# A change to a kernel

A Trainium2 kernel in raw Bass for eight cores. Each change is traced through the code before it is run; then its result is given, and at the end why.

## The inputs

From the reference program:

~~~python
kernel_name = 'mk_conv_preact_d1_conv_nchw384_be76ce'
_drawn_inputs = setup_inputs
def setup_inputs(seed: int = 0):
    np.random.seed(seed)
    _w = jnp.asarray
    def _rec_inputs():
        import jax
        import jax.numpy as jnp
        _gk = jax.random.key(seed)
        x = -4.65e-05 + 0.9999 * jax.random.normal(jax.random.fold_in(_gk, 1), (2, 384, 256, 256), jnp.float32)
        return x
    x = _rec_inputs()
    def _L0_conv_setup():
        import jax, jax.numpy as jnp
        import numpy as np
        B, DIM, H, W = (2, 384, 256, 256)
        HID = DIM * 1
        P = 8
        key = jax.random.key(seed)
        k0, k1, k2, k3, k4 = jax.random.split(key, 5)
        x = jax.random.normal(k0, (B, DIM, H, W), jnp.float32)
        fft_filter = jax.random.normal(k1, (HID, P, P // 2 + 1), jnp.float32)
        w_in = jax.random.normal(k2, (HID, DIM), jnp.float32) * (1.0 / np.sqrt(DIM))
        w_dw = jax.random.normal(k3, (HID, 1, 3, 3), jnp.float32) * (1.0 / 3.0)
        w_out = jax.random.normal(k4, (DIM, HID // 2), jnp.float32) * (1.0 / np.sqrt(HID // 2))
        return {'x': x, 'fft_filter': fft_filter, 'w_in': w_in, 'w_dw': w_dw, 'w_out': w_out}
    _L0_conv_all = _L0_conv_setup()
    _L0_conv_in = {k: v for k, v in _L0_conv_all.items() if k in ('fft_filter', 'w_in', 'w_dw', 'w_out', )}
    del _L0_conv_all
    return {
        "x": x,
        "L0_conv_fft_filter": _L0_conv_in["fft_filter"],
        "L0_conv_w_in": _L0_conv_in["w_in"],
        "L0_conv_w_dw": _L0_conv_in["w_dw"],
        "L0_conv_w_out": _L0_conv_in["w_out"],
    }
def setup_inputs(seed=0):
    import zlib
    import numpy as np
    out = dict(_drawn_inputs(seed))
    spreads = {}
    factors = {}
    for name, (base, spread) in spreads.items():
        noise = np.random.default_rng([zlib.crc32(name.encode()), seed]).standard_normal(out[name].shape)
        drawn = base * np.exp(spread * noise) if base else spread * noise
        out[name] = jnp.asarray(drawn.astype(out[name].dtype))
    for name, factor in factors.items():
        out[name] = (out[name] * factor).astype(out[name].dtype)
    return out
~~~

## The kernel

This version passes the check below. Parts that the changes do not touch are left out, as marked.

~~~python
from contextlib import ExitStack
import concourse.bass as bass
from concourse import mybir
F32 = mybir.dt.float32
F32R = mybir.dt.float32r
ALU = mybir.AluOpType
ACT = mybir.ActivationFunctionType
P = 128
EDGE = 8
NB, CH, H, W = 2, 384, 256, 256
CORES = 8
SIDE = H // 2
KT = CH // P
GROUPS = 32
CPG = CH // GROUPS
EPS = 1e-5
SR = 2 * EDGE
OWN = SIDE // SR
STRIPS = OWN + 1
TW = SIDE + 2
NPAIR = 4
PARTS = SIDE // (NPAIR * EDGE)
GROUPS_X = OWN * PARTS + 2
PC = NPAIR * EDGE
MOST = NPAIR + 1
UNIT = 2
XRING = 6
STRIP_PAIRS = PARTS * NPAIR + 1
PAIRS = OWN * STRIP_PAIRS + 2 * NPAIR + 1
UNITS = -(-PAIRS // UNIT)
AHEAD = 3
BXRING = AHEAD + 2
TFRING = 2 * NPAIR + 1
LOW_BY_VECTOR = range(AHEAD, 2 * STRIP_PAIRS + NPAIR)
def rests_before(n):
    return n - len(range(LOW_BY_VECTOR.start, min(max(n, LOW_BY_VECTOR.start), LOW_BY_VECTOR.stop)))
F_BANKS, M_BANKS, O_BANKS = 3, 2, 3
EARLY = 16
BN = 512
CHUNK = 2048
NCHUNK = H * W // CHUNK
IN_PIECES = KT * NCHUNK - 2
RING = 6
HID2 = CH // 2
LO = HID2 - P
def has_more(g):
    return g % PARTS == PARTS - 1 or g == GROUPS_X - 1
def pairs_of(g):
    first = g // PARTS * STRIP_PAIRS + g % PARTS * NPAIR
    return range(first, first + NPAIR + has_more(g)) if g < GROUPS_X else range(0)
def part_of(n):
    S, q = n // STRIP_PAIRS, n % STRIP_PAIRS
    p = min(q // NPAIR, (1 if S == OWN else PARTS - 1))
    return S * PARTS + p, q - p * NPAIR
FIRST_COLS = 3 * PC // 2
WINDOWS = ([(0, 1, SR - 1, 0, FIRST_COLS), (0, 1, SR - 1, FIRST_COLS, SIDE - FIRST_COLS)]
           + [(S, 0, SR, 0, SIDE) for S in range(1, OWN - 1)]
           + [(OWN - 1, 0, SR // 2, 0, SIDE), (OWN - 1, SR // 2, SR // 2, 0, SIDE), (OWN, 0, 1, 0, SIDE)])
NW = len(WINDOWS)
TENSOR_WINDOWS = (NW - 3, NW - 2)
SUMMED_AFTER = {(NW - 3, 1): NW - 3, (NW - 3, PARTS - 1): NW - 2}
PRODUCT_LATER = {0: 1, **{w: 0 for w in range(1, NW - 3)}, NW - 3: 5}
OUT_SLOTS = {1: (5, 6, 7, 8, 9, 10, 11, 12, 12, 13, 13, 14),
             NW - 3: (3, 4, 8, 8, 13, 13, 13, 13, 18, 18, 18, 18),
             NW - 2: (8, 13, 13, 18, 18, 18), NW - 1: (8, 13, 13, 18, 18, 18), NW: (13, 18, 18)}
OUT_SLOTS.update({S: (3, 5, 6, 7, 8, 10, 11, 12, 13, 15, 15, 16) for S in range(2, NW - 3)})
def win_strip(w):
    return WINDOWS[w][0]
def win_first(w):
    return WINDOWS[w][1]
def win_rows(w):
    return WINDOWS[w][2]
def area(w):
    _, r0, nr, c0, nc = WINDOWS[w]
    return slice(r0, r0 + nr), slice(c0, c0 + nc)
def chunks(w):
    _, r0, nr, _, cols = WINDOWS[w]
    per = 512 // cols
    return [(max(r, r0), min(r + per, r0 + nr)) for r in range(r0 // per * per, r0 + nr, per)]
def out_products(w, p, i):
    if not 0 <= w < NW:
        return []
    every = [(m, n) for m in range(KT) for n in range(len(chunks(w)))]
    slots = OUT_SLOTS[w + 1]
    if len(every) != len(slots):
        slots = [slots[j * len(slots) // len(every)] for j in range(len(every))]
    return [job for job, slot in zip(every, slots) if slot == p * MOST + i]
def products_before(w):
    return sum(KT * len(chunks(v)) for v in range(w))
def there_before(w):
    def meet(v):
        return all(a.start < b.stop and b.start < a.stop for a, b in zip(area(v), area(w)))
    return max([v + 1 for v in range(w) if meet(v)], default=0)
def half_rows(w, h):
    mid = win_rows(w) // 2
    return slice(0, mid) if h == 0 else slice(mid, win_rows(w))
def bank_jobs(S, p):
    g = S * PARTS + p
    inverses = [("t", S, p, k) for k in range(KT)] if g < GROUPS_X else []
    inverses += [("right", S)] if g < GROUPS_X and has_more(g) else []
    slots = [[] for _ in range(MOST)]
    few = len(pairs_of(g + 1)) < NPAIR
    for i, name in enumerate(inverses):
        slots[1 if few or S == 0 else min(i, 2)].append(name)
    for i in range(MOST):
        slots[i] += [("y", S - 1, m, c) for m, c in out_products(S - 1, p, i)]
    return slots
COLUMNS = {"t": 4 * 3, "right": 5, "y": 20}
PAIR_COLUMNS = 40
def tensor_share(S, p, i):
    work, until = 0, 0
    for v in range(PARTS):
        pairs = pairs_of(S * PARTS + v + 1)
        for n in range(len(pairs)):
            work += PAIR_COLUMNS
            if (v, n) == (p, i):
                until = work
            work += sum(COLUMNS[job[0]] for job in bank_jobs(S, v)[n])
        work += sum(COLUMNS[job[0]] for jobs in bank_jobs(S, v)[len(pairs):] for job in jobs)
        if (v, len(pairs)) == (p, i):
            until = work
    return until / work
def _bank_uses():
    use, n = {}, 0
    for S in range(NW + 1):
        for p in range(PARTS):
            names = sum(bank_jobs(S, p), [])
            if (S, p) in SUMMED_AFTER:
                w = SUMMED_AFTER[S, p]
                names += [("taps", w, c) for c in range(len(chunks(w)))]
            for name in names:
                use[name] = n
                n += 1
    return use
USE = _bank_uses()
DMA_TAPS = {2: ((0, 1), (0, -1)), 0: ((0, 1), (0, -1))}
DMA_WINDOWS = range(2, NW - 3)
SUM_IN = {2: 0, 0: 1}
TMPS = 2
LATE = range(1, NW - 3)
def dma_taps(tile, w):
    return DMA_TAPS.get(tile, ()) if w in DMA_WINDOWS else ()
def dma_before(w):
    return sum(v < w for v in DMA_WINDOWS)
def products_made(w, tile, i):
    return 4 * dma_before(w) + list(DMA_TAPS).index(tile) * 2 + i + 1
def vector_first(w):
    return 2 if 2 <= w < NW - 3 else 0
def vector_taps(tile, w):
    if tile == 1 and w in TENSOR_WINDOWS:
        return 0
    return (9 if tile == vector_first(w) else 8) - len(dma_taps(tile, w))
def centers_before(tile, w):
    return sum(tile != vector_first(v) and not (tile == 1 and v in TENSOR_WINDOWS) for v in range(w))
def taps_before(tile, w):
    return sum(vector_taps(tile, v) for v in range(w))
def conv_kernel(nc, x_all, x_px, x_own, w_in, w_out, w_dw, filt, dft, dft_t, select, group_mean, diag, out):
    with ExitStack() as ctx:
        def sb(name, shape, dt=F32):
            return ctx.enter_context(nc.sbuf_tensor(name, shape, dt))
        def sem(name):
            return ctx.enter_context(nc.semaphore(name))
        t_buf = sb("t_buf", [P, 2, KT, SR + 2, TW])
        acc = sb("acc", [P, KT, SR, SIDE])
# ... lines 165 to 184 left out
        taps = sb("taps", [P, KT, 10])
# ... lines 186 to 199 left out
        ps = ctx.enter_context(nc.psum_tensor("ps", [P, 8, 512], F32))
# ... lines 201 to 224 left out
        emptied = sem("emptied")
# ... lines 226 to 232 left out
        summed = sem("summed")
        tap = [sem(f"tap{k}") for k in range(KT)]
        gelu_ready = sem("gelu_ready")
        g_ready = sem("g_ready")
        g1_ready = sem("g1_ready")
        g2_ready = sem("g2_ready")
        w_done = sem("w_done")
# ... lines 240 to 244 left out
        def wait(eng, s, value):
            if value > 0:
                eng.wait_ge(s, value)
        def t_whole(S):
            return USE["right", S] + 1
# ... lines 250 to 262 left out
        def tap_diag(tap):
            return xt[:].rearrange("p u q c -> p (u q c)")[:, tap * P:(tap + 1) * P]
        def tmp_of(w, k, i):
            return tmp[:, SUM_IN[k] if i == 0 else 1 - SUM_IN[k], area(w)[0]]
        def gelu2(w):
            rows, cols = area(w)
            if w == 0:
                return tmp[P - LO:P, 0, rows, cols]
            return t_buf[P - LO:P, win_strip(w) % 2, 2, rows, 1 + cols.start:1 + cols.stop]
        def t_there(w):
            return USE["t", 0, 1, KT - 1] + 1 if w == 0 else t_whole(win_strip(w))
        y_last = xt[:, XRING - 1, UNIT - 1].rearrange("p (m c) -> p m c", m=KT)
        def y_of(w, m):
            if w == NW - 1:
                return y_last[:, m:m + 1]
            rows, cols = area(w)
            if w == NW - 2:
                return tmp[:, m // 2, SR // 2 * (m % 2):SR // 2 * (m % 2 + 1)]
            return y[:, m, rows, cols]
        def own(x, w, m):
            first, cols = win_strip(w) * SR - 1 + win_first(w), area(w)[1]
            return x[m, :, first:first + win_rows(w), cols]
        def bank(use):
            return ps[:, F_BANKS + M_BANKS + use % O_BANKS]
        def dft_bank(n):
            return ps[:, n % F_BANKS, 0:CH]
        def mix_bank(n):
            return ps[:, F_BANKS + n % M_BANKS, 0:CH]
        def t_bank(S, p, k):
            cols = PC if S < OWN else 2 * PC
            rows = SR if S < OWN else 1
            return bank(USE["t", S, p, k])[:, 0:rows * cols].rearrange("p (r c) -> p r c", c=cols)
        block = ctx.enter_context(nc.Block())
        @block.sync
        def _(sp):
# ... lines 298 to 306 left out
            def load(u):
                if u >= UNITS:
                    return
                if u >= XRING:
                    sp.wait_ge(b_done, (u - XRING + 1) * UNIT)
                pairs = min(UNIT, PAIRS - u * UNIT)
                sp.dma_start(xt[:, u % XRING, 0:pairs].rearrange("p q c -> p (q c)"), x_px[u, :, 0:pairs * CH]
                             ).then_inc(xt_in[u % XRING], 16)
            def store(w, m):
                if not 0 <= w < NW:
                    return
                if w >= NW - 2:
                    sp.wait_ge(emptied, USE["y", w, m, len(chunks(w)) - 1] + 1)
                elif w == NW - 3:
                    sp.wait_ge(late_res_in[m], 16)
                else:
                    sp.wait_ge(res_in[m], (w + 1) * 16)
                sp.dma_start(own(out, w, m), y_of(w, m)).then_inc(stored[m] if w < NW - 3 else late_stored, 16)
            def load_late_x():
                sp.wait_ge(gelu_ready, (NW - 3) * 2)
                sp.wait_ge(b_done, PAIRS)
                for w in (NW - 2, NW - 1):
                    for m in range(KT):
                        sp.dma_start(y_of(w, m), own(x_own, w, m)).then_inc(late_x_in, 16)
            for n in range(KT * NCHUNK):
# ... lines 332 to 335 left out
                if n < IN_PIECES:
                    sp.dma_start(ring[:, n % RING],
                                 x_all[n // NCHUNK, n % NCHUNK]).then_inc(chunk_in[n % RING], 16)
                    continue
                for i in range(CHUNK // BN):
                    piece = slice(i * BN, (i + 1) * BN)
                    sp.dma_start(ring[:, n % RING, piece], x_all[n // NCHUNK, n % NCHUNK, :, piece]
                                 ).then_inc(piece_in[n - IN_PIECES][i], 16)
            for u in range(2, XRING):
                load(u)
            u = XRING
            for S in range(NW + 1):
                for p in range(PARTS):
                    pairs = pairs_of(S * PARTS + p + 1)
                    while u < UNITS and pairs and (u - XRING + 1) * UNIT <= pairs[-1] + 1 + AHEAD:
                        load(u)
                        u += 1
                    if p < 2:
                        store(S - 2, p + 1)
                        if (S, p) == (NW - 3, 1):
                            load_late_x()
                    elif p == 2:
                        store(S - 1, 0)
            store(NW - 1, 1)
            store(NW - 1, 2)
            for m in range(KT):
                sp.wait_ge(stored[m], (NW - 3) * 16)
            sp.wait_ge(late_stored, 3 * KT * 16)
        @block.gpsimd
        def _(pool):
            nc.gpsimd.memset(wo2_lo[0:P - LO].bitcast(F32), 0.0).then_inc(wo2_padded, 1)
            pool.wait_ge(stat_ready, KT)
            nc.gpsimd.memset(t_buf[:, :, :, :, 0:1], 0.0).then_inc(zeroed, 1)
            nc.gpsimd.memset(t_buf[:, 0, :, 1, 1:TW], 0.0).then_inc(zeroed, 1)
            nc.gpsimd.memset(pool_s[:], 0.0).then_inc(pool_step, 1)
            def add_x(w, m):
                if not 0 <= w < NW - 2:
                    return
                pool.wait_ge(emptied, USE["y", w, m, len(chunks(w)) - 1] + 1)
                pool.dma_start(y_of(w, m), own(x_own, w, m), accum_op=ALU.add
                               ).then_inc(res_in[m] if w < NW - 3 else late_res_in[m], 16)
            fences = [0]
            def fence():
                fences[0] += 1
                pool.wait_ge(pool_step, fences[0])
                nc.gpsimd.tensor_tensor(pool_s[:, 1:2], pool_s[:, 0:1], pool_s[:, 0:1], ALU.add).then_inc(pool_step, 1)
            def add_pair(w, k):
                if not dma_taps(k, w):
                    return
                pool.wait_ge(tmp_ready, products_made(w, k, 1))
                fence()
                pool.dma_start(tmp_of(w, k, 0), tmp_of(w, k, 1), accum_op=ALU.add).then_inc(pair_in[k], 16)
            def add_taps(w, k):
                if not dma_taps(k, w):
                    return
                pool.wait_ge(tap[k], taps_before(k, w + 1))
                pool.wait_ge(pair_in[k], dma_before(w + 1) * 16)
                fence()
                pool.dma_start(acc[:, k, *area(w)], tmp_of(w, k, 0), accum_op=ALU.add).then_inc(tap_in[k], 16)
            for S in range(NW + 1):
                add_pair(S, 2)
                add_taps(S, 2)
                add_x(S - 1, 0)
                add_pair(S, 0)
                add_taps(S, 0)
                add_x(S - 1, 1)
                add_x(S - 1, 2)
        @block.tensor
        def _(pe):
            pe.wait_ge(set_in, 176)
            nc.tensor.matmul(ps[:, 7, 0:CH], sel_s, filt_s, start=True, stop=True).then_inc(filter_made, 1)
            def group_sum(n, bank):
                pe.wait_ge(gs, (1, 6)[n])
                nc.tensor.matmul(ps[:, bank, 0:1], gmean_s, gst[:, (0, 3)[n]:(1, 4)[n]],
                                 start=True, stop=True).then_inc(gp, 1)
            def mean_share(bank):
                pe.wait_ge(gs, 13)
                for k in range(KT):
                    for c in range(KT):
                        mm = nc.tensor.matmul(ps[:, bank, k:k + 1], wi[:, c, k * P:(k + 1) * P], gst[:, 11:12],
                                              start=(c == 0), stop=(c == KT - 1))
                mm.then_inc(gp, 1)
            def forward(n):
                if n >= PAIRS:
                    return
                u, q = divmod(n, UNIT)
                if q == 0:
                    pe.wait_ge(xt_in[u % XRING], (u // XRING + 1) * 16)
                wait(pe, lo_ready, n - F_BANKS + 1)
                for k in range(KT):
                    mm = nc.tensor.matmul(dft_bank(n)[:, k * P:(k + 1) * P],
                                          xt[:, u % XRING, q, k * P:(k + 1) * P], dft_s[:],
                                          start=(k == 0), stop=(k == KT - 1))
                mm.then_inc(b_done, 1)
            def rest(n):
                if n >= PAIRS or n in LOW_BY_VECTOR:
                    return
                if n == 0:
                    pe.wait_ge(diag_ready, 1)
                pe.wait_ge(bx_ready, n + 1)
                nc.tensor.matmul(dft_bank(n), minus_one[:], bx_hi[:, n % BXRING], start=False, stop=True,
                                 skip_group_check=True).then_inc(rest_done, 1)
            def mix(n):
                pe.wait_ge(lo_ready, n + 1)
                wait(pe, tf_ready, n - M_BANKS + 1)
                for k in range(KT):
                    hi = bx_hi[:, n % BXRING, k * P:(k + 1) * P]
                    lo = bx_lo[:, n % BXRING, k * P:(k + 1) * P]
                    if n == 0:
                        pe.wait_ge(wi_split, 2 * (k + 1))
                    nc.tensor.matmul(mix_bank(n), hi, wi_hi[:, k], start=(k == 0), stop=False)
                    nc.tensor.matmul(mix_bank(n), hi, wi_lo[:, k], start=False, stop=False)
                    mm = nc.tensor.matmul(mix_bank(n), lo, wi_hi[:, k], start=False, stop=(k == KT - 1))
                mm.then_inc(a_done, 1)
            def through_mixing(n):
                forward(n + AHEAD)
                mix(n)
                rest(n + AHEAD - 1)
            by_patch = dftt_s[:].rearrange("f (a r c) -> f a r c", a=2, c=EDGE)
            def inverse(S, p, k):
# ... lines 456 to 462 left out
                use = USE["t", S, p, k]
                wait(pe, emptied, use - O_BANKS + 1)
                for q in range(NPAIR):
                    o = t_bank(S, p, k)
# ... lines 467 to 475 left out
            def inverse_right(S):
                use = USE["right", S]
                pairs = pairs_of(min((S + 1) * PARTS, GROUPS_X) - 1)
                wait(pe, emptied, use - O_BANKS + 1)
                px = (by_patch[:, 0, 0, 0:2] if S == OWN
                      else dftt_s[:].rearrange("f (r c) -> f r c", c=EDGE)[:, :, 0])
                for k in range(KT):
                    mm = nc.tensor.matmul(bank(use)[:, k * SR:k * SR + px.shape[1]],
                                          tf[:, pairs[NPAIR] % TFRING, k * P:(k + 1) * P], px,
                                          start=True, stop=True)
                mm.then_inc(d_done, 1)
            def outward(w, m, n):
# ... lines 488 to 490 left out
                use = USE["y", w, m, n]
                wait(pe, emptied, use - O_BANKS + 1)
                r0, r1 = chunks(w)[n]
                cols = area(w)[1]
                c = cols.stop - cols.start
                o = bank(use)[:, 0:(r1 - r0) * c].rearrange("p (r c) -> p r c", c=c)
                mw = slice(m * P, (m + 1) * P)
                nc.tensor.matmul(o, wo1_hi[:, mw], g1_hi[:, r0:r1, cols], start=True, stop=False)
                nc.tensor.matmul(o, wo1_lo[:, mw], g1_hi[:, r0:r1, cols], start=False, stop=False)
                nc.tensor.matmul(o, wo1_hi[:, mw], g1_lo[:, r0:r1, cols], start=False, stop=False)
                nc.tensor.matmul(o, wo2_hi[:, mw], g2[:, r0:r1, cols], start=False, stop=False)
                nc.tensor.matmul(o, wo2_lo[:, mw], g2[:, r0:r1, cols],
                                 start=False, stop=True).then_inc(w_done, 1)
            def bank_job(name, *which):
                {"t": inverse, "right": inverse_right, "y": outward}[name](*which)
            def sum_taps(w):
                pe.wait_ge(diag_made, 9)
                pe.wait_ge(emptied, t_there(w))
                pe.wait_ge(halo_ready, win_strip(w) * KT)
                for n, (r0, r1) in enumerate(chunks(w)):
                    use = USE["taps", w, n]
                    wait(pe, emptied, use - O_BANKS + 1)
                    o = bank(use).rearrange("p (r c) -> p r c", c=SIDE)
                    for tap in range(9):
                        di, dj = tap // 3, tap % 3
                        mm = nc.tensor.matmul(o, tap_diag(tap),
                                              t_buf[:, win_strip(w) % 2, 1, r0 + di:r1 + di, dj:dj + SIDE],
                                              start=(tap == 0), stop=(tap == 8))
                    mm.then_inc(summed, 1)
            for n in range(AHEAD):
                forward(n)
                if n < AHEAD - 1:
                    rest(n)
            for n in range(2):
                group_sum(n, 4 + n)
            for n in pairs_of(0):
                through_mixing(n)
            mean_share(6)
            pe.wait_ge(wo_split, 4)
            pe.wait_ge(wo2_padded, 1)
            for S in range(NW + 1):
                for p in range(PARTS):
                    pairs = pairs_of(S * PARTS + p + 1)
                    for i, jobs in enumerate(bank_jobs(S, p)):
                        if i < len(pairs):
                            through_mixing(pairs[i])
                        for job in jobs:
                            bank_job(*job)
                    if (S, p) in SUMMED_AFTER:
                        sum_taps(SUMMED_AFTER[S, p])
        @block.scalar
        def _(act):
            def evacuate_forward(n):
                if n >= PAIRS:
                    return
                act.wait_ge(b_done, n + 1)
                wait(act, a_done, n - BXRING + 1)
                nc.scalar.activation(bx_hi[:, n % BXRING], dft_bank(n), ACT.Identity).then_inc(bx_ready, 1)
            def evacuate_rest(n):
                if n >= PAIRS or n in LOW_BY_VECTOR:
                    return
                act.wait_ge(rest_done, rests_before(n) + 1)
                if n == LOW_BY_VECTOR.stop:
                    act.wait_ge(lo_ready, n)
                nc.scalar.activation(bx_lo[:, n % BXRING], dft_bank(n), ACT.Identity).then_inc(lo_ready, 1)
            def buffer_free(S, k):
                if S >= 2:
                    w = S - 1
                    act.wait_ge(tap[k], taps_before(k, w + 1))
                    if k == 2:
                        act.wait_ge(g_ready, w * 2 + 1)
            def evacuate_inverse(S, p, k):
                done = KT * (S * PARTS + p) + S
                rows, cols = (1, 2 * PC) if S == OWN else (SR, PC)
                act.wait_ge(d_done, done + k + 1)
                if p == 0:
                    buffer_free(S, k)
                nc.scalar.activation(t_buf[:, S % 2, k, 2:2 + rows, 1 + p * cols:1 + (p + 1) * cols],
                                     t_bank(S, p, k), ACT.Identity, bias=beta[:, k:k + 1]).then_inc(emptied, 1)
            def evacuate_right(S):
                act.wait_ge(d_done, KT * min((S + 1) * PARTS, GROUPS_X) + S + 1)
                rows = 1 if S == OWN else SR
                for k in range(KT):
                    last = nc.scalar.activation(t_buf[:, S % 2, k, 2:2 + rows, TW - 1],
                                                bank(USE["right", S])[:, k * SR:k * SR + rows],
                                                ACT.Identity, bias=beta[:, k:k + 1])
                last.then_inc(emptied, 1)
            def evacuate_out(w, m, n):
                if w >= NW - 2:
                    return
                act.wait_ge(w_done, products_before(w) + m * len(chunks(w)) + n + 1)
                if n == 0:
                    wait(act, stored[m], there_before(w) * 16)
                r0, r1 = chunks(w)[n]
                dst = y_of(w, m)[:, r0 - win_first(w):r1 - win_first(w)]
                c = dst.shape[2]
                nc.scalar.activation(dst, bank(USE["y", w, m, n])[:, 0:(r1 - r0) * c
                                                                  ].rearrange("p (r c) -> p r c", c=c),
                                     ACT.Identity).then_inc(emptied, 1)
            def evacuate(name, *which):
                {"t": evacuate_inverse, "right": evacuate_right, "y": evacuate_out}[name](*which)
            def halo(S, k):
                if not 1 <= S < STRIPS:
                    return
                act.wait_ge(emptied, t_whole(S - 1))
                buffer_free(S, k)
                nc.scalar.activation(t_buf[:, S % 2, k, 0:2], t_buf[:, (S - 1) % 2, k, SR:SR + 2],
                                     ACT.Identity).then_inc(halo_ready, 1)
            def make_diag():
                act.wait_ge(b_done, PAIRS)
                for n in range(9):
                    nc.scalar.activation(tap_diag(n), minus_one[:].bitcast(F32), ACT.Copy,
                                         scale=taps[:, 1, n:n + 1]).then_inc(diag_made, 1)
            def evacuate_taps(w, n):
                act.wait_ge(summed, TENSOR_WINDOWS.index(w) * len(chunks(w)) + n + 1)
                if n == 0:
                    act.wait_ge(g1_ready, there_before(w) * 2)
                r0, r1 = chunks(w)[n]
                nc.scalar.activation(acc[:, 1, r0:r1], bank(USE["taps", w, n]).rearrange("p (r c) -> p r c", c=SIDE),
                                     ACT.Copy, scale=-1.0).then_inc(emptied, 1)
            def center(w, k, h):
                if not 0 <= w < NW:
                    return
                if h == 0:
                    act.wait_ge(emptied, t_there(w))
                    wait(act, halo_ready, win_strip(w) * KT)
                    wait(act, (g_ready, g1_ready, g2_ready)[k], there_before(w) * 2)
                dst, src, weight = dw_ops(w, k)[0][0]
                rows = half_rows(w, h)
                if rows.stop > rows.start:
                    ins = nc.scalar.activation(dst[:, rows], src[:, rows], ACT.Copy, scale=weight)
                if h == 1:
                    ins.then_inc(center_ready[k], 1)
            def product(w, k, i, h):
                if not dma_taps(k, w):
                    return
                if h == 0:
                    if (k, i) == (2, 0):
                        act.wait_ge(emptied, t_there(w))
                        wait(act, halo_ready, win_strip(w) * KT)
                        wait(act, pair_in[0], dma_before(w) * 16)
                    elif k == 2:
                        wait(act, tap_in[0], dma_before(w) * 16)
                    else:
                        act.wait_ge((pair_in if i == 0 else tap_in)[2], dma_before(w + 1) * 16)
                _, src, weight = dw_ops(w, k)[1][i]
                rows = half_rows(w, h)
                ins = nc.scalar.activation(tmp_of(w, k, i)[:, rows], src[:, rows], ACT.Copy, scale=weight)
                if h == 1:
                    ins.then_inc(tmp_ready, 1)
            def gelu(w, k, h):
                if not 0 <= w < NW:
                    return
                if h == 0:
                    if dma_taps(k, w):
                        act.wait_ge(tap_in[k], dma_before(w + 1) * 16)
                    else:
                        act.wait_ge(tap[k], taps_before(k, w + 1))
                src = (acc[:, 0] if k == 0 else acc[0:LO, 2])[:, *area(w)]
                dst = src if k == 0 else gelu2(w)
# ... lines 651 to 653 left out
                if h == 1:
                    ins.then_inc(gelu_ready, 1)
            def leading_part(w, k, h):
                if not 0 <= w < NW:
                    return
                if h == 0:
                    act.wait_ge(g_ready, w * 2 + (2 if k == 1 else 1))
                    wait(act, w_done, products_before(there_before(w)))
                half = slice(0, P) if k == 1 else slice(P - LO, P)
                rows = slice(win_first(w) + half_rows(w, h).start, win_first(w) + half_rows(w, h).stop)
# ... lines 664 to 668 left out
            for n in range(AHEAD):
                evacuate_forward(n)
                if n < AHEAD - 1:
                    evacuate_rest(n)
            act.wait_ge(gs, 7)
            nc.scalar.activation(gst[:, 5:6], gst[:, 4:5], ACT.Sqrt).then_inc(ga, 1)
            act.wait_ge(zeroed, 2)
            for n in pairs_of(0):
                evacuate_forward(n + AHEAD)
                evacuate_rest(n + AHEAD - 1)
            act.wait_ge(beta_ready, 1)
            for S in range(NW + 1):
                w = S
                def halves(task, *which):
                    return [lambda h=h: task(*which, h) for h in range(2)]
                def whole(task, *which):
                    return [lambda: task(*which)]
                l1, l2 = halves(leading_part, w - 1, 1), halves(leading_part, w, 2)
                c0, c1, c2 = (halves(center, w, k) for k in range(KT))
                if w in TENSOR_WINDOWS:
                    c1 = [lambda n=n, w=w: evacuate_taps(w, n) for n in range(len(chunks(w)))]
                m = [halves(product, w, k, i) for k in DMA_TAPS for i in range(2)]
                g0, g2nd = halves(gelu, w, 0), halves(gelu, w, 2)
                h0, h1, h2 = (whole(halo, S, k) for k in range(KT))
                if w == 0:
                    between = (
                        MOST * ([],),
                        ([], [], c2[:1], c2[1:], []),
                        (c1[:1], c1[1:], [], [], []),
                        ([], [], g2nd[:1], g2nd[1:], []),
                    )
                elif w == NW:
                    between = ((l1, [], [], [], []),) + (PARTS - 1) * (MOST * ([],),)
                elif w == NW - 3:
                    between = (
                        (c2, l1, [], [], [make_diag]),
                        ([], [], h0 + h1 + h2, [], c1[:1] + g0 + g2nd + c1[1:]),
                        MOST * ([],),
                        ([], [], [], [], l2),
                    )
                elif w == NW - 2:
                    c1_last, c2_last = halves(center, NW - 1, 1), halves(center, NW - 1, 2)
                    between = (
                        (c2, l1, c2_last, c1_last, []),
                        (g0, c1[:1] + g2nd + c1[1:], [], [], []),
                        (l2, [], [], [], []),
                        (halves(leading_part, w, 1), [], [], [], []),
                    )
                elif w == NW - 1:
                    between = (
                        MOST * ([],),
                        MOST * ([],),
                        (g2nd, g0, [], [], []),
                        ([], [], [], [], l2),
                    )
                elif w == 1:
                    before = halves(leading_part, 0, 2) + halves(gelu, 0, 0)
                    between = (
                        (before + l1[:1], l1[1:], c2[:1], c2[1:], []),
                        (c1[:1], c1[1:], [], [], []),
                        ([], [], h0, h1, h2),
                        (g2nd[:1], g2nd[1:], g0, l2, []),
                    )
                else:
                    between = (
                        (m[0], l1, m[1][:1], m[1][1:], []),
                        (c0, [], m[2][:1], m[2][1:], []),
                        (m[3], c1, g2nd[:1], g2nd[1:], []),
                        (h0 + h1, h2, l2, g0[:1], g0[1:]),
                    )
                for p in range(PARTS):
                    pairs = pairs_of(S * PARTS + p + 1)
                    for i in range(MOST):
# ... lines 742 to 750 left out
        def _(dve):
# ... lines 752 to 780 left out
            def link(ins):
                done[0] += 1
                ins.then_inc(gs, 1)
                dve.wait_ge(gs, done[0])
            v = [gst[:, n:n + 1] for n in range(12)]
            link(nc.vector.tensor_reduce(v[0], mv[:, :, 0], mybir.AxisListType.X, ALU.add))
# ... lines 787 to 808 left out
            def filtered(n):
                dve.wait_ge(a_done, n + 1)
                if n >= TFRING:
                    g = part_of(n - TFRING)[0]
                    dve.wait_ge(d_done, (g + 1) * KT + g // PARTS + has_more(g))
                nc.vector.tensor_tensor(tf[:, n % TFRING], mix_bank(n), fil[:], ALU.mult).then_inc(tf_ready, 1)
                low_part(n + AHEAD)
            def low_part(n):
                if n not in LOW_BY_VECTOR:
                    return
                dve.wait_ge(bx_ready, n + 1)
                if n == LOW_BY_VECTOR.start:
                    dve.wait_ge(lo_ready, n)
                wait(dve, a_done, n - BXRING + 1)
                nc.vector.tensor_tensor(bx_lo[:, n % BXRING], dft_bank(n), bx_hi[:, n % BXRING].bitcast(F32),
                                        ALU.subtract).then_inc(lo_ready, 1)
            def window(w):
                def first(k, op):
                    dst, src, weight = op
                    dve.wait_ge(emptied, t_there(w))
                    wait(dve, halo_ready, win_strip(w) * KT)
                    wait(dve, g_ready if k == 0 else g2_ready, there_before(w) * 2)
                    nc.vector.tensor_scalar(dst, src, weight, None, ALU.mult).then_inc(tap[k], 1)
                def other(k, n, op):
                    dst, src, weight = op
                    if n == 0 and k != vector_first(w):
                        dve.wait_ge(center_ready[k], centers_before(k, w + 1))
                    wait(dve, tap[k], taps_before(k, w) + n)
                    nc.vector.scalar_tensor_tensor(dst, src, weight, dst, ALU.mult, ALU.add).then_inc(tap[k], 1)
                def product(k):
                    second = 2 if w in TENSOR_WINDOWS else 0
                    dve.wait_ge(gelu_ready, w * 2 + (2 if k == second else 1))
                    if k == 0:
                        if w in TENSOR_WINDOWS:
                            dve.wait_ge(emptied, USE["taps", w, len(chunks(w)) - 1] + 1)
                        else:
                            dve.wait_ge(tap[1], taps_before(1, w + 1))
                        a = acc[:, 1, *area(w)]
                        nc.vector.tensor_tensor(a, a, acc[:, 0, *area(w)], ALU.mult).then_inc(g_ready, 1)
                    else:
                        a = acc[P - LO:P, 2, *area(w)]
                        nc.vector.tensor_tensor(a, a, gelu2(w), ALU.mult).then_inc(g_ready, 1)
                todo = []
                for k in range(KT):
                    centers, _, others = dw_ops(w, k)
                    steps = [lambda k=k, o=centers[0]: first(k, o)] if k == vector_first(w) else []
                    n0 = len(steps)
                    steps += [lambda k=k, n=n, o=o, n0=n0: other(k, n + n0, o) for n, o in enumerate(others)]
                    todo.append(steps)
                a, b, c = todo
                if 2 <= w < NW - 2:
                    return c + a + b[:4], b[4:], [lambda: product(2), lambda: product(0)]
                ops = a[:-2]
                for n in range(2):
                    ops += a[len(a) - 2 + n:len(a) - 1 + n] + c[n:n + 1]
                c = c[2:]
                ops += c[:-3]
                for n in range(3):
                    ops += c[len(c) - 3 + n:][:1] + b[n:n + 1]
                b = b[3:]
                return ops, b, [lambda: product(2), lambda: product(0)]
            def rest_of_g(w, k):
                dve.wait_ge(g1_ready if k == 1 else g2_ready, w * 2 + 1)
                wait(dve, w_done, products_before(there_before(w)))
                if k == 1:
                    nc.vector.tensor_tensor(g1_lo[:, *area(w)], acc[:, 1, *area(w)],
                                            g1_hi[:, *area(w)].bitcast(F32), ALU.subtract).then_inc(g1_ready, 1)
                else:
                    nc.vector.tensor_tensor(g2[0:LO, *area(w)], acc[P - LO:P, 2, *area(w)],
                                            g2[P - LO:P, *area(w)].bitcast(F32), ALU.subtract).then_inc(g2_ready, 1)
            def plus_x(w, i):
                m, n = divmod(i, len(chunks(w)))
                use = USE["y", w, m, n]
                if i == 0:
                    dve.wait_ge(late_x_in, 2 * KT * 16)
                dve.wait_ge(emptied, use)
                dve.wait_ge(w_done, products_before(w) + i + 1)
                r0, r1 = chunks(w)[n]
                y_rows = y_of(w, m)[:, r0 - win_first(w):r1 - win_first(w)]
                nc.vector.tensor_tensor(y_rows, bank(use)[:, 0:(r1 - r0) * SIDE].rearrange("p (r c) -> p r c", c=SIDE),
                                        y_rows, ALU.add).then_inc(emptied, 1)
            for n in pairs_of(0):
                filtered(n)
            dve.wait_ge(gp, 3)
            nc.vector.tensor_tensor(beta[:], ps[:, 6, 0:KT], taps[:, :, 9], ALU.mult).then_inc(beta_ready, 1)
            for S in range(NW + 1):
                w = S
                ops = []
                if w < NW - 1:
                    most, b, products = window(w)
                    ops = most + products[:1] + b + products[1:]
                rests = [lambda w=w, k=k: rest_of_g(w - 1, k) for k in (2, 1)]
                if w == NW - 2:
                    most, b, last_products = window(NW - 1)
                    last_taps = most + b
                    ops[-1:-1] = last_taps[3:6]
                    ops[-5:-5] = last_taps[:3]
                    ops[8:8] = rests[:1]
                    ops[12:12] = rests[1:]
                elif w == NW - 1:
                    ops = last_taps[6:7] + rests[:1] + last_taps[7:9] + rests[1:]
                    left = last_taps[9:] + last_products
                    count = KT * len(chunks(w - 1))
                    for i in range(count):
                        ops += left[len(left) * i // count:len(left) * (i + 1) // count]
                        ops += [lambda w=w, i=i: plus_x(w - 1, i)]
                elif w == NW:
                    ops = rests + [lambda w=w, i=i: plus_x(w - 1, i) for i in range(KT)]
                elif w == 1:
                    ops[0:0] = rests[:1]
                    ops[4:4] = rests[1:]
                elif w:
                    ops[2:2] = rests[1:]
                if w in LATE:
                    ops[-2:-2] = [lambda w=w: rest_of_g(w, 2)]
                if w - 1 in PRODUCT_LATER:
                    ops[PRODUCT_LATER[w - 1]:PRODUCT_LATER[w - 1]] = [late]
                if w in PRODUCT_LATER:
                    late = ops.pop()
                at = 0
                for p in range(PARTS):
                    pairs = pairs_of(S * PARTS + p + 1)
                    for i in range(len(pairs) + 1):
                        part = p + (i + 1) / (len(pairs) + 1)
                        done = (part - 1.4) / (PARTS - 1.4) if w == 0 else part / PARTS
                        if 1 <= S < OWN:
                            done = tensor_share(S, p, i)
                        until = max(at, int(len(ops) * done + 1e-6))
                        for op in ops[at:until]:
                            op()
                        at = until
                        if i < len(pairs):
                            filtered(pairs[i])
def _constants(np):
    rows = np.arange(EDGE)
    basis, entries = [], []
    for k1 in range(EDGE):
        for k2 in range(EDGE // 2 + 1):
            angle = 2 * np.pi * (k1 * rows[:, None] + k2 * rows[None, :]) / EDGE
            k1n = (-k1) % EDGE
# ... lines 949 to 973 left out
def kernel(x, L0_conv_fft_filter, L0_conv_w_in, L0_conv_w_dw, L0_conv_w_out):
# ... lines 975 to 1016 left out
    args = [nc.dram_tensor(f"in_{n}", maps[0][n].shape, mybir.dt.from_np(maps[0][n].dtype),
                           kind="ExternalInput").ap() for n in names]
    out = nc.dram_tensor("out", (KT, P, SIDE, SIDE), F32, kind="ExternalOutput").ap()
# ... lines 1020 to 1031 left out
~~~

## The check

Each version is built for the chip and then run in the instruction-level simulator with its race detector on. The run must end, and the outputs must be finite and agree with the reference within bounds. A version can fail by a data race, a semaphore race, a deadlock, NaN or inf, wrong values, a read of memory that it has not written, or a refusal by the build. The simulator fills memory that was never written with NaN and refuses most reads of bytes that still belong to an earlier tile.

## Change 1, to the kernel above

~~~diff
--- before.py
+++ after.py
@@ -57,12 +57,12 @@
            + [(S, 0, SR, 0, SIDE) for S in range(1, OWN - 1)]
            + [(OWN - 1, 0, SR // 2, 0, SIDE), (OWN - 1, SR // 2, SR // 2, 0, SIDE), (OWN, 0, 1, 0, SIDE)])
 NW = len(WINDOWS)
-TENSOR_WINDOWS = (NW - 3, NW - 2)
-SUMMED_AFTER = {(NW - 3, 1): NW - 3, (NW - 3, PARTS - 1): NW - 2}
-PRODUCT_LATER = {0: 1, **{w: 0 for w in range(1, NW - 3)}, NW - 3: 5}
+TENSOR_WINDOWS = (NW - 3, NW - 2, NW - 1)
+SUMMED_AFTER = {(NW - 3, 1): (NW - 3,), (NW - 3, PARTS - 1): (NW - 2, NW - 1)}
+PRODUCT_LATER = {0: 1, **{w: 0 for w in range(1, NW - 3)}}
 OUT_SLOTS = {1: (5, 6, 7, 8, 9, 10, 11, 12, 12, 13, 13, 14),
-             NW - 3: (3, 4, 8, 8, 13, 13, 13, 13, 18, 18, 18, 18),
-             NW - 2: (8, 13, 13, 18, 18, 18), NW - 1: (8, 13, 13, 18, 18, 18), NW: (13, 18, 18)}
+             NW - 3: (4, 4, 4, 4, 5, 5, 5, 5, 7, 7, 7, 7),
+             NW - 2: (4, 4, 4, 5, 5, 5), NW - 1: (8, 13, 13, 18, 18, 18), NW: (13, 18, 18)}
 OUT_SLOTS.update({S: (3, 5, 6, 7, 8, 10, 11, 12, 13, 15, 15, 16) for S in range(2, NW - 3)})
 def win_strip(w):
     return WINDOWS[w][0]
@@ -125,8 +125,7 @@
     for S in range(NW + 1):
         for p in range(PARTS):
             names = sum(bank_jobs(S, p), [])
-            if (S, p) in SUMMED_AFTER:
-                w = SUMMED_AFTER[S, p]
+            for w in SUMMED_AFTER.get((S, p), ()):
                 names += [("taps", w, c) for c in range(len(chunks(w)))]
             for name in names:
                 use[name] = n
@@ -350,14 +349,17 @@
                     while u < UNITS and pairs and (u - XRING + 1) * UNIT <= pairs[-1] + 1 + AHEAD:
                         load(u)
                         u += 1
+                    if S > NW - 3:
+                        continue
                     if p < 2:
                         store(S - 2, p + 1)
                         if (S, p) == (NW - 3, 1):
                             load_late_x()
                     elif p == 2:
                         store(S - 1, 0)
-            store(NW - 1, 1)
-            store(NW - 1, 2)
+            for w, m in ((-4, 1), (-4, 2), (-3, 0), (-2, 0), (-3, 1), (-2, 1), (-3, 2), (-2, 2),
+                         (-1, 0), (-1, 1), (-1, 2)):
+                store(NW + w, m)
             for m in range(KT):
                 sp.wait_ge(stored[m], (NW - 3) * 16)
             sp.wait_ge(late_stored, 3 * KT * 16)
@@ -510,7 +512,7 @@
                 for n, (r0, r1) in enumerate(chunks(w)):
                     use = USE["taps", w, n]
                     wait(pe, emptied, use - O_BANKS + 1)
-                    o = bank(use).rearrange("p (r c) -> p r c", c=SIDE)
+                    o = bank(use)[:, 0:(r1 - r0) * SIDE].rearrange("p (r c) -> p r c", c=SIDE)
                     for tap in range(9):
                         di, dj = tap // 3, tap % 3
                         mm = nc.tensor.matmul(o, tap_diag(tap),
@@ -536,8 +538,8 @@
                             through_mixing(pairs[i])
                         for job in jobs:
                             bank_job(*job)
-                    if (S, p) in SUMMED_AFTER:
-                        sum_taps(SUMMED_AFTER[S, p])
+                    for w in SUMMED_AFTER.get((S, p), ()):
+                        sum_taps(w)
         @block.scalar
         def _(act):
             def evacuate_forward(n):
@@ -602,12 +604,12 @@
                     nc.scalar.activation(tap_diag(n), minus_one[:].bitcast(F32), ACT.Copy,
                                          scale=taps[:, 1, n:n + 1]).then_inc(diag_made, 1)
             def evacuate_taps(w, n):
-                act.wait_ge(summed, TENSOR_WINDOWS.index(w) * len(chunks(w)) + n + 1)
+                act.wait_ge(summed, sum(len(chunks(v)) for v in TENSOR_WINDOWS if v < w) + n + 1)
                 if n == 0:
                     act.wait_ge(g1_ready, there_before(w) * 2)
                 r0, r1 = chunks(w)[n]
-                nc.scalar.activation(acc[:, 1, r0:r1], bank(USE["taps", w, n]).rearrange("p (r c) -> p r c", c=SIDE),
-                                     ACT.Copy, scale=-1.0).then_inc(emptied, 1)
+                sums = bank(USE["taps", w, n])[:, 0:(r1 - r0) * SIDE].rearrange("p (r c) -> p r c", c=SIDE)
+                nc.scalar.activation(acc[:, 1, r0:r1], sums, ACT.Copy, scale=-1.0).then_inc(emptied, 1)
             def center(w, k, h):
                 if not 0 <= w < NW:
                     return
@@ -698,28 +700,29 @@
                         ([], [], g2nd[:1], g2nd[1:], []),
                     )
                 elif w == NW:
-                    between = ((l1, [], [], [], []),) + (PARTS - 1) * (MOST * ([],),)
+                    between = (MOST * ([],),) * PARTS
                 elif w == NW - 3:
+                    c2_next, g2_next = halves(center, w + 1, 2), halves(gelu, w + 1, 2)
                     between = (
                         (c2, l1, [], [], [make_diag]),
-                        ([], [], h0 + h1 + h2, [], c1[:1] + g0 + g2nd + c1[1:]),
+                        ([], g2nd, h0 + h1 + h2, c2_next, l2 + g0 + c1[:1] + g2_next + c1[1:]),
                         MOST * ([],),
-                        ([], [], [], [], l2),
+                        MOST * ([],),
                     )
                 elif w == NW - 2:
-                    c1_last, c2_last = halves(center, NW - 1, 1), halves(center, NW - 1, 2)
+                    c2_last, c1_last = halves(center, NW - 1, 2), [lambda: evacuate_taps(NW - 1, 0)]
                     between = (
-                        (c2, l1, c2_last, c1_last, []),
-                        (g0, c1[:1] + g2nd + c1[1:], [], [], []),
-                        (l2, [], [], [], []),
+                        (l1, c2_last + l2, c1[:1] + g0, c1[1:] + c1_last, []),
                         (halves(leading_part, w, 1), [], [], [], []),
+                        MOST * ([],),
+                        MOST * ([],),
                     )
                 elif w == NW - 1:
                     between = (
+                        (g2nd + g0, l2, halves(leading_part, w, 1), [], []),
                         MOST * ([],),
                         MOST * ([],),
-                        (g2nd, g0, [], [], []),
-                        ([], [], [], [], l2),
+                        MOST * ([],),
                     )
                 elif w == 1:
                     before = halves(leading_part, 0, 2) + halves(gelu, 0, 0)
@@ -836,8 +839,7 @@
                     wait(dve, tap[k], taps_before(k, w) + n)
                     nc.vector.scalar_tensor_tensor(dst, src, weight, dst, ALU.mult, ALU.add).then_inc(tap[k], 1)
                 def product(k):
-                    second = 2 if w in TENSOR_WINDOWS else 0
-                    dve.wait_ge(gelu_ready, w * 2 + (2 if k == second else 1))
+                    dve.wait_ge(gelu_ready, w * 2 + (2 if k == 0 else 1))
                     if k == 0:
                         if w in TENSOR_WINDOWS:
                             dve.wait_ge(emptied, USE["taps", w, len(chunks(w)) - 1] + 1)
@@ -856,7 +858,9 @@
                     steps += [lambda k=k, n=n, o=o, n0=n0: other(k, n + n0, o) for n, o in enumerate(others)]
                     todo.append(steps)
                 a, b, c = todo
-                if 2 <= w < NW - 2:
+                if w >= NW - 3:
+                    return c, a, [lambda: product(2), lambda: product(0)]
+                if w >= 2:
                     return c + a + b[:4], b[4:], [lambda: product(2), lambda: product(0)]
                 ops = a[:-2]
                 for n in range(2):
@@ -894,26 +898,27 @@
             for S in range(NW + 1):
                 w = S
                 ops = []
-                if w < NW - 1:
+                if w < NW - 3:
                     most, b, products = window(w)
                     ops = most + products[:1] + b + products[1:]
                 rests = [lambda w=w, k=k: rest_of_g(w - 1, k) for k in (2, 1)]
-                if w == NW - 2:
-                    most, b, last_products = window(NW - 1)
-                    last_taps = most + b
-                    ops[-1:-1] = last_taps[3:6]
-                    ops[-5:-5] = last_taps[:3]
-                    ops[8:8] = rests[:1]
-                    ops[12:12] = rests[1:]
+                if w == NW - 3:
+                    c, a, half = window(w)
+                    own_rests = [lambda w=w, k=k: rest_of_g(w, k) for k in (2, 1)]
+                    ops = c[:2] + rests[1:] + c[2:] + a[:3] + half[:1] + a[3:] + own_rests[:1]
+                elif w == NW - 2:
+                    c, a, products = window(w)
+                    c_last, a_last, last_products = window(NW - 1)
+                    own_rests = [lambda w=w, k=k: rest_of_g(w, k) for k in (2, 1)]
+                    ops = c + a[:3] + products[:1] + a[3:4] + half[1:] + a[4:6] + own_rests[:1] + rests[1:] + a[6:]
+                    ops += c_last + a_last[:6] + products[1:] + a_last[6:] + last_products[:1] + own_rests[1:]
+                    ops += last_products[1:]
                 elif w == NW - 1:
-                    ops = last_taps[6:7] + rests[:1] + last_taps[7:9] + rests[1:]
-                    left = last_taps[9:] + last_products
-                    count = KT * len(chunks(w - 1))
-                    for i in range(count):
-                        ops += left[len(left) * i // count:len(left) * (i + 1) // count]
-                        ops += [lambda w=w, i=i: plus_x(w - 1, i)]
+                    last_rests = [lambda w=w, k=k: rest_of_g(w, k) for k in (2, 1)]
+                    sums = [lambda w=w, i=i: plus_x(w - 1, i) for i in range(KT * len(chunks(w - 1)))]
+                    ops = sums[:1] + last_rests + sums[1:]
                 elif w == NW:
-                    ops = rests + [lambda w=w, i=i: plus_x(w - 1, i) for i in range(KT)]
+                    ops = [lambda w=w, i=i: plus_x(w - 1, i) for i in range(KT)]
                 elif w == 1:
                     ops[0:0] = rests[:1]
                     ops[4:4] = rests[1:]
@@ -933,6 +938,8 @@
                         done = (part - 1.4) / (PARTS - 1.4) if w == 0 else part / PARTS
                         if 1 <= S < OWN:
                             done = tensor_share(S, p, i)
+                        elif S == OWN:
+                            done = min(part * 0.45, 1) if p == 0 else 1
                         until = max(at, int(len(ops) * done + 1e-6))
                         for op in ops[at:until]:
                             op()
~~~

### Trace

1. Hunks in order.
 - TENSOR_WINDOWS gains NW-1; SUMMED_AFTER holds tuples; PRODUCT_LATER loses NW-3; OUT_SLOTS changes for NW-3 and NW-2. This touches USE, the three O banks and `emptied`.
 - `_bank_uses` loops over the tuple.
 - SP: stores after S = NW-3 move to the end (`stored`, `late_stored`).
 - `sum_taps` and `evacuate_taps` slice the bank to the chunk; the `summed` count becomes a sum.
 - ACT: `between` changes for w = NW-3 to NW.
 - DVE: `product` waits by k alone; `window` returns c, a for the last three windows; ops for S = NW-3 to NW are rebuilt (`g_ready`, `g1_ready`, `g2_ready`, `tap`); `done` changes at S == OWN.

2. Numbers. OWN = 8 and PARTS = 4. WINDOWS has 2 + 6 + 2 + 1 = 11 entries, so NW = 11. Window 8 is strip 7 rows 0:8, window 9 is strip 7 rows 8:16, and window 10 is strip 8 row 0. `chunks` gives 2, 2 and 1. At S = 8 the pairs of p = 0 are 140 to 144; p ≥ 1 has none.

3. Bank order. Uses at S = 8: t0 to t2, y7 m=0 (slot 4), y7 m=1 (slot 5), t0 to t2 and right, y7 m=2 (slot 7), taps 8 (two), then after p = 3 taps 9 (two) and taps 10 (one). S = 9: y8 in slots 4 and 5. S = 10: y9. S = 11: y10. Does ACT empty in that order? Taps 8 sit in p = 1 slot 4, after y7 m=2 in slot 2. At S = 9 the taps 9 sit in slots 2 and 3 and taps 10 in slot 3, ahead of y8 in slot 4. DVE's `plus_x` takes y9 and y10 after `dve.wait_ge(emptied, use)`. The printed lists agree with USE. The ACT loop body is left out, so its placing within a slot is not shown, but the slots themselves differ.

4. `summed`. Window 8 waits 1 and 2, window 9 waits 3 and 4, window 10 waits 0+2+2+0+1 = 5. PE increments once per chunk in the order 8, 9, 10. The one-row bank slice is 128 columns, within a bank.

5. `gelu_ready`. Windows 0 to 7 leave 16. ACT order is then `g2nd` (8,2) = 17, `g0` (8,0) = 18, `g2_next` (9,2) = 19, (9,0) = 20, (10,2) = 21, (10,0) = 22. `product` waits `w * 2 + (2 if k == 0 else 1)`: 17/18, 19/20, 21/22. Each value names the intended gelu.

6. Can S = 8 stall? DVE ops: late product(0) of 7, c[0:2], rest(7,1), c[2:], a[:3], product(2) of 8, a[3:], rest(8,2), which is 21 ops. At p = 0, `part * 0.45` releases 1, 3, 4, 6, 7, 9 of them around the filtered pairs. Op 0 takes `g_ready` to 16, which frees `l1` (leading_part(7,1)) in ACT slot 1, which frees rest(7,1). c(8) needs center(8,2), in slot 0. At p = 1, gelu(8,2) waits for c(8), product(2) for gelu 17, and `l2` for `g_ready` 17. rest(8,2) waits for `l2`. gelu(8,0) waits for a(8). make_diag needs `b_done` 145, and `forward(n + AHEAD)` reaches 144 at i = 1. No cycle shows.

7. `g_ready`, taken value by value. Its increments are the two lines in `product`, both on DVE. Product(2) and product(0) of windows 0 to 7 give 16, the last being the late one at the head of S = 8. At S = 8, `half[:1]` is product(2) of 8, giving 17. At S = 9:
`ops = c + a[:3] + products[:1] + a[3:4] + half[1:] + a[4:6] + own_rests[:1] + rests[1:] + a[6:]`.
Here `products` is window 9's list `[lambda: product(2), lambda: product(0)]`, so `products[:1]` is product(2) of 9 and gives 18. `half[1:]`, product(0) of 8, comes two ops later and gives 19. Before the change, PRODUCT_LATER put product(0) of 8 at index 5 of S = 9, ahead of window 9's product(2).

8. Who waits for 18 as "window 8 finished"? At S = 9, `l1 = halves(leading_part, w - 1, 1)` is leading_part(8, 1), first in ACT's p = 0, with `act.wait_ge(g_ready, w * 2 + (2 if k == 1 else 1))` = 18. That value now means product(2) of window 9. Its body is partly left out, but for k = 1 it makes the leading part of `acc[:, 1]`: `rest_of_g` subtracts `g1_hi` from `acc[:, 1, *area(w)]` and waits for `g1_ready` w*2+1. Product(0) of 8 writes exactly that area in place: `nc.vector.tensor_tensor(a, a, acc[:, 0, *area(w)], ALU.mult)`.

9. Does anything else hold ACT back until that product? The second wait of leading_part(8,1) is `w_done` ≥ products_before(8), met by y7 at S = 8. ACT's preceding tasks are gelu(9,2) and evacuate_taps(8,1), neither waiting for product(0) of 8. On DVE, c(9) and a[:3] run, product(2) of 9 waits for gelu 19 and gives 18, then a[3] (one more tap over 8 rows by 128 columns) goes before product(0) of 8. ACT is freed at 18 while DVE still has a[3] and the product ahead. DVE's product waits only for `gelu_ready` 18 and `emptied`, neither behind leading_part(8,1). So ACT's read and DVE's write of acc[:, 1, 0:8] are unordered. The Trainium skill's overview page says that engines run in parallel and synchronise only through semaphores. The finding stands on printed waits.

10. Is leading_part(9,2) also early? It waits 19, which product(0) of 8 gives, after product(2) of 9 on DVE; its data is ready. leading_part(9,1) waits 20, product(0) of 9. Window 10 waits 21 and 22 in order. Only window 8's leading part of tile 1 is mis-counted.

11. Remaining places. evacuate_taps(10,0) overwrites acc row 0 of tile 1 after `g1_ready` ≥ there_before(10) * 2 = 18, which is rest(8,1). center(10,2) waits `g2_ready` 18, which rest(8,2) gave at S = 8. rest(8,1) on DVE waits for `g1_ready` 17 from the early leading part, so nothing stalls there. SP's final stores wait on `emptied`, `late_res_in` or `res_in`. load_late_x still needs `gelu_ready` 16 and `b_done` 145, and its `y_last` columns 4224 to 4607 of xt lie clear of the nine diagonals in columns 0 to 1151.

12. Weighing. No stall was found ahead of S = 9. The first fault expected is the unordered pair in acc[:, 1] rows 0:8: ACT's leading_part(8,1), released by `g_ready` = 18 from window 9's product(2), against DVE's product(0) of window 8. The order of `ops` is fixed, so the missing ordering holds on every schedule, and the race detector should report it before any comparison of values. The forecast is a data race.

Verdict before the run: it fails with a data race (chance of passing: 5 in 100).

### Result

The version failed with a data race.

~~~text
RaceCondition: Single-core race (core 0)
READ(acc) without proper synchronization with prior op WRITE(acc) which is DVE instruction #834, but this READ is only synchronized with DVE instructions through #832.
Prior Instruction I-7559 : DVE TensorTensor wait:S[emptied]>=200 out=[dt.float32@acc_set+2048:[[6144, 128], [1, 1024]]] in=[dt.float32@acc_set+2048:[[6144, 128], [1, 1024]], dt.float32@acc_set:[[6144, 128], [1, 1024]]] op=AluOpType.mult  update:S[g_ready]++1
Current Instruction I-5896 : ACT Activation wait:S[w_done]>=87 out=[dt.float32r@g1_hi_set:[[2048, 128], [1, 512]]] in=[dt.float32@acc_set+2048:[[6144, 128], [1, 512]], 0, 1, 0] func=ActivationFunctionType.Identity 
~~~

## Trying a fix

Steps 7 to 9 found it: DVE instruction #834, writing acc_set+2048, is product(0) of window 8; the Activation into g1_hi is leading_part(8, 1). Product(0) of 8 must raise `g_ready` to 18, ahead of window 9's product(2). The swap also corrects window 10's `first(0)`, which waits for 18.

~~~diff
--- before.py
+++ after.py
@@ -911,5 +911,5 @@
                     c_last, a_last, last_products = window(NW - 1)
                     own_rests = [lambda w=w, k=k: rest_of_g(w, k) for k in (2, 1)]
-                    ops = c + a[:3] + products[:1] + a[3:4] + half[1:] + a[4:6] + own_rests[:1] + rests[1:] + a[6:]
+                    ops = c + a[:3] + half[1:] + products[:1] + a[3:6] + own_rests[:1] + rests[1:] + a[6:]
                     ops += c_last + a_last[:6] + products[1:] + a_last[6:] + last_products[:1] + own_rests[1:]
                     ops += last_products[1:]
~~~

18 now means product(0) of window 8 and 19 means product(2) of window 9, as `leading_part` counts them. The moved product waits for gelu 18 and for taps 8, which ACT empties behind gelu(9, 2); that gelu needs only c(9), still ahead on DVE, so no cycle shows. The operation count stays the same. The remaining risk is a fault in the rebuilt end that the race hid, or in the left-out wait lines of `outward`. Chance of passing: 86 in 100.

The patched version passed the check.

The run confirms that the new order passes the check; the patched version was not run on a chip. The patch cures the fault. It gives up the early place of window 9's product(2), which now queues behind window 8's product(0) and its wait for the last taps chunk. "taps 8, which ACT empties behind gelu(9, 2)" holds for the second chunk; `c1[:1]` comes ahead. "left-out wait lines of `outward`" is a guess at their content.

## Why change 1 failed

`g_ready` is one counter, and `leading_part` reads a value of it as the name of a product; the rule comes from those printed waits. Before the change, PRODUCT_LATER kept the increments in window order.

A chip would be exposed too: the Trainium skill's overview says that engines run in parallel and synchronise only through semaphores. ACT could then copy the sum before the multiply. This is not run on a chip.

The trace in hindsight. Steps 7 to 9 decided it: the values of `g_ready`, what the waits take them to mean, and the absence of any other hold on ACT.

Step 10 is false where it says "Only window 8's leading part of tile 1 is mis-counted." `first` of window 10, tile 0, also waits `g_ready` for there_before(10) * 2 = 18, meant for window 8's last product. DVE issues it well after that product; the message names an Activation on ACT, so it is not the reported pair.

Step 8 leaned on `rest_of_g` for what the partly omitted `leading_part` reads; the message settles that. The patched version's pass settles, for the simulator, the doubts about stalls and bank order in steps 3, 6 and 11.

To carry over. When a change reorders operations that increment one shared counter, list the value each operation now gives, and check every wait that uses a value to mean one particular operation or set of operations, on the same engine as well as on the others.
